# A change to a kernel

A Trainium2 kernel in raw Bass. Each change is traced through the code before it is run; then its result is given, and at the end why.

## The inputs

From the reference program:

~~~python
kernel_name = 'mk_gnn_resnorm_d1_gnn_r16_bf87d7'
_drawn_inputs = setup_inputs
def setup_inputs(seed: int=0):
    np.random.seed(seed)
    _w = jnp.asarray
    def _rec_inputs():
        import jax
        import jax.numpy as jnp
        _gk = jax.random.key(seed)
        x = 0.0002542 + 0.9999 * jax.random.normal(jax.random.fold_in(_gk, 1), (6250, 128), jnp.float32)
        src = jax.random.randint(jax.random.fold_in(_gk, 2), (100000,), 0, 6250, jnp.int32)
        dst = jnp.minimum((6250 * jax.random.uniform(jax.random.fold_in(_gk, 3), (100000,)) ** 2.0).astype(jnp.int32), 99999)
        _o = jnp.argsort(dst, stable=True)
        src = src[_o]
        dst = dst[_o]
        edge_type_4 = jax.random.randint(jax.random.fold_in(_gk, 12), (100000,), 0, 4, jnp.int32)
        return (x, src, dst, edge_type_4)
    x, src, dst, edge_type_4 = _rec_inputs()
    def _L0_gnn_setup():
        import jax, jax.numpy as jnp
        import numpy as np
        N_NODES = 6250
        N_EDGES = 40000
        D = 128
        N_REL = 4
        N_LAYERS = 3
        def _rgcn_conv(x, edge_index, edge_type, W, root, bias):
            src, dst = (edge_index[0], edge_index[1])
            x_src = x[src]
            out = x @ root + bias
            for r in range(N_REL):
                mask = (edge_type == r).astype(x.dtype)
                s = jax.ops.segment_sum(x_src * mask[:, None], dst, num_segments=N_NODES)
                c = jax.ops.segment_sum(mask, dst, num_segments=N_NODES)
                mean = s / jnp.maximum(c, 1.0)[:, None]
                out = out + mean @ W[r]
            return out
        key = jax.random.key(seed)
        k = jax.random.split(key, 6)
        edge_index = jax.random.randint(k[0], (2, N_EDGES), 0, N_NODES, dtype=jnp.int32)
        edge_type = jax.random.randint(k[1], (N_EDGES,), 0, N_REL, dtype=jnp.int32)
        x_init = jax.random.normal(k[2], (N_NODES, D), dtype=jnp.float32)
        scale = 1.0 / np.sqrt(D)
        weights = jax.random.normal(k[3], (N_LAYERS, N_REL, D, D), dtype=jnp.float32) * scale
        roots = jax.random.normal(k[4], (N_LAYERS, D, D), dtype=jnp.float32) * scale
        biases = jax.random.normal(k[5], (N_LAYERS, D), dtype=jnp.float32) * 0.01
        return {'edge_index': edge_index, 'edge_type': edge_type, 'x_init': x_init, 'weights': weights, 'roots': roots, 'biases': biases}
    _L0_gnn_all = _L0_gnn_setup()
    _L0_gnn_in = {k: v for k, v in _L0_gnn_all.items() if k in ('weights', 'roots', 'biases')}
    del _L0_gnn_all
    return {'x': x, 'src': src, 'dst': dst, 'edge_type_4': edge_type_4, 'L0_gnn_weights': _L0_gnn_in['weights'], 'L0_gnn_roots': _L0_gnn_in['roots'], 'L0_gnn_biases': _L0_gnn_in['biases']}
def setup_inputs(seed=0):
    import zlib
    import numpy as np
    out = dict(_drawn_inputs(seed))
    spreads = {}
    factors = {'L0_gnn_biases': 7.639}
    for name, (base, spread) in spreads.items():
        noise = np.random.default_rng([zlib.crc32(name.encode()), seed]).standard_normal(out[name].shape)
        drawn = base * np.exp(spread * noise) if base else spread * noise
        out[name] = jnp.asarray(drawn.astype(out[name].dtype))
    for name, factor in factors.items():
        out[name] = (out[name] * factor).astype(out[name].dtype)
    return out
~~~

## The kernel

This version passes the check below. Parts that the changes do not touch are left out, as marked.

~~~python
import math
import numpy as np
import concourse.bass as bass
import concourse.mybir as mybir
from contextlib import ExitStack
F32 = mybir.dt.float32
I32 = mybir.dt.int32
U8 = mybir.dt.uint8
BF16 = mybir.dt.bfloat16
F16 = mybir.dt.float16
ALU = mybir.AluOpType
ACT = mybir.ActivationFunctionType
AX = mybir.AxisListType
P = 128
D = 128
NR = 4
# ... lines 17 to 23 left out
CH = 7
class Plan:
    def __init__(self, N, E):
        self.N, self.E = N, E
# ... lines 28 to 30 left out
        self.NB = NB = -(-N // P)
        node = lambda g: N * (g / NG) ** 2
        self.need = [max(0, int((node(g) - 96) // P)) for g in range(2 * NP)]
        self.win = []
# ... lines 35 to 45 left out
        self.TH = 4 * g
        self.slot0, n = [], 0
        for _, _, c in self.win:
# ... lines 49 to 51 left out
        last = self.win[-1][0]
# ... lines 53 to 57 left out
        self.chunks = [list(range(a, min(a + CH, NB))) for a in range(0, NB, CH)]
        self.phases, cur = [], []
        for w, (a, b, _) in enumerate(self.win):
# ... lines 61 to 67 left out
    pl = Plan(N, E)
    e = np.arange(P, dtype=np.float32)
    base, cap = [], []
    for w, (_, _, c) in enumerate(pl.win):
# ... lines 72 to 85 left out
def schedule(pl, R):
    gather, land = 1.04, 2.5
    sparse = list(range(pl.G1, pl.NG))
    NS, W, NCH = len(sparse), len(pl.win), len(pl.chunks)
    ntile = [min(4, pl.NT - 4 * g) for g in sparse]
    pieces = [(w, g) for w, (a, b, _) in enumerate(pl.win) for g in range(a, b)]
    layers, pools = [], []
    for li in range(NL):
# ... lines 94 to 104 left out
        dense, NX = [], -(-pl.NB // 4)
        if li:
            dense += [("X", b) for b in range(NX)]
        for w in range(W):
            for k in range(NCH):
                if w == 0 and li == 0:
# ... lines 111 to 116 stand in the diff
        late0 = set(late)
        loaded = 0
        def step_pool():
            nonlocal pool
            n = len(arrive)
            can = n < NS and (n < R or n - R < len(eaten))
            at = max(pool, eaten[n - R] if can and n >= R else 0.0)
            hungry = left and len(recorded) - (left[0][1] > pl.win[left[0][0]][0]) < started + 1
# ... lines 125 to 138 left out
        while True:
# ... lines 140 to 146 left out
            nx = dense[0] if dense else None
            if nx and nx[0] == "C" and li == 0 and loaded <= nx[1]:
                nx = None
# ... lines 150 to 171 left out
            elif nx:
                dense.pop(0)
                items.append(nx)
                if nx[0] == "X":
                    pe += 1.2
# ... lines 177 to 185 stand in the diff
                ahead = []
                if n < len(arrive):
                    ahead.append(arrive[n])
                if li == 0 and loaded in recorded:
                    ahead.append(recorded[loaded])
                if ahead and min(ahead) > pe:
                    pe = min(ahead)
# ... lines 193 to 198 left out
        for w in range(W - 1):
            at, to = items.index(("G", w)), items.index(("C", w + 1, 0))
# ... lines 201 to 205 left out
def rgcn_kernel(nc, x, src, dst, typ, weights, roots, biases, c_ident, c_iota, c_tri, c_col, c_valid, c_need,
                c_most, c_iota16, c_bucket, out):
    N, E = x.shape[0], src.shape[0]
    pl = Plan(N, E)
    NP, NG, NT, NB, NSL, TH = pl.NP, pl.NG, pl.NT, pl.NB, pl.NSL, pl.TH
# ... lines 211 to 213 left out
    R = 12
    NS = 3
    YS = 4
    NO = 6
    AS = 3
# ... lines 219 to 221 left out
    W = len(pl.win)
    NCH = len(pl.chunks)
    NX = -(-NB // 4)
# ... lines 225 to 229 left out
    layers, pools = schedule(pl, R)
# ... lines 231 to 237 left out
    for li, items in enumerate(layers):
        for n, it in enumerate(items):
# ... lines 240 to 260 left out
        last = max([n for n, g in enumerate(sparse) if pl.need[g] <= k])
        return acc_of[li, ("S", last)]
    y_no = {(0, k): k for k in range(NB)}
    for li, items in enumerate(layers):
        for it in items:
# ... lines 266 to 268 left out
    for li, items in enumerate(layers):
        for it in items:
            if it[0] in "SG":
                g_of[li, it] = len(g_uses)
                g_uses.append(("s_acc", acc_of[li, it]))
            elif it[0] == "E":
                g_of[li, it] = len(g_uses)
                g_uses.append(("s_rev", y_no[li + 1, it[1]] + 1))
    chunk_no = {}
    for li, items in enumerate(layers):
        for it in items:
            if it[0] == "C":
# ... lines 281 to 293 stand in the diff
        ps = lambda name, shape: ctx.enter_context(nc.psum_tensor(name, shape, F32))
        sem = lambda name: ctx.enter_context(nc.semaphore(name))
        ctx.enter_context(nc.allow_non_contiguous_dma("the biases, one element a partition"))
        Y = [nc.dram_tensor(f"ytab{i}", [NK, D], F32).ap() for i in range(2)]
        acc_dram = nc.dram_tensor("acc_dram", [(NB + 1) * P, D], F32).ap()
        NC = -(-(NK + P) // P)
        cnt_dram = nc.dram_tensor("cnt_dram", [NC * P, 1], F32).ap()
        cf_dram = nc.dram_tensor("cf_dram", [NP, 2 * NR], F32).ap()
        over = max(b - a for a, b, _ in pl.win) * 512
        rec_dram = nc.dram_tensor("rec_dram", [NSL * P + over, 2], F32).ap()
        a_dram = [nc.dram_tensor(f"a_dram{w}", [P, NB * NR * P], F16).ap() for w in range(W)]
        ident, iota, tri = sb("ident", [P, P]), sb("iota", [P, P]), sb("tri", [P, 2, P])
# ... lines 306 to 312 stand in the diff
        carry = sb("carry", [NR, 2, NP + 2])
        cin = sb("cin", [NP, 2, NR])
        chk = sb("chk", [NP, 8])
        viol = sb("viol", [P, 4])
        basew = sb("basew", [P, W + 1])
        starts = [g for g, _, _ in pl.win] + [pl.G1]
        NF = starts[-1] // 2 + 1
        cfirst = sb("cfirst", [NP, 2, NR])
        cfb = sb("cfb", [P, NF, 2, NR])
        delta = sb("delta", [P, W])
# ... lines 323 to 325 left out
        relc, wc, dstc = sb("relc", [P, NT4]), sb("wc", [P, NT4]), sb("dstc", [P, NT4])
        posc = sb("posc", [P, TH], I32)
        recv = sb("recv", [P, TH, 2])
        B = [sb("node0", [P, NW]), sb("node1", [P, NW])]
        wt = sb("wt", [P, NL, NR, D])
        rt = sb("rt", [P, NL, D])
        bt = sb("bt", [P, NL])
# ... lines 333 to 338 stand in the diff
        tot = V[:, 2 * W * NB:3 * W * NB].rearrange("p (w b) -> p w b", b=NB)
        offs = V[:, 3 * W * NB:4 * W * NB].rearrange("p (w b) -> p w b", b=NB)
        assert 3 * TH + 4 * (NP + 2) <= NS * 4 * P
        sv = S[:].rearrange("p s i c -> p (s i c)")
        blk, tmpi, relw = (sv[:, i * TH:(i + 1) * TH] for i in range(3))
        blk, tmpi = blk.bitcast(I32), tmpi.bitcast(I32)
        rowt = sv[0:NR, 3 * TH:3 * TH + 4 * (NP + 2)].rearrange("r (a b c) -> r a b c", a=2, b=2)
        ms, left = V[:, 0:NR * P], V[:, NR * P:3 * NR * P]
        oh = V[:, NR * P:NR * P + NO * (1 + NR) * P // 2].bitcast(BF16).rearrange("p (v c) -> p v c", v=NO)
        ohs, ohk = oh[:, :, 0:P], oh[:, :, P:(1 + NR) * P]
# ... lines 349 to 351 left out
        rs = sb("rs", [P, 4])
        epst = sb("epst", [P, 1])
        xn = ring[:, 0:NB * P].rearrange("p (k f) -> p k f", f=D)
# ... lines 355 to 361 stand in the diff
        valid, a_idx, a_dstf, a_rel, a_w = (row(i) for i in range(5, 10))
        same_p, same_n, mask, fwd, bwd = row(2), row(3), row(4), row(6), row(7)
        sc = U[:, 10 * RW:10 * RW + scn + 1]
        m8 = U[:, 10 * RW + scn + 1:10 * RW + scn + 1 + -(-scn // 4)].bitcast(U8)
        xs = U[:, 0:xw].bitcast(BF16).rearrange("p (s k f) -> p s k f", s=3, f=D)
        aring = U[:, xw:xw + aw].bitcast(F16).rearrange("p (s i c) -> p s i c", s=AS, c=NR * P)
        cinv = U[:, xw + aw:xw + aw + cw].rearrange("p (w c) -> p w c", c=NR * P)
# ... lines 369 to 371 left out
        psY = [ps("psY0", [P, 512]), ps("psY1", [P, 512])]
        psT = [ps("psT0", [P, 512]), ps("psT1", [P, 512])]
        psD, psB = ps("psD", [P, 512]), ps("psB", [P, 512])
# ... lines 375 to 388 stand in the diff
        dview = dst.rearrange("(a e) -> a e", a=1)
        nxt0 = min(7, NB - 2)
        def node_src(li):
# ... lines 392 to 415 left out
        def a_view(w, k):
            ks = pl.chunks[k]
# ... lines 418 to 422 left out
        def sync_engine(e):
            e.dma_start(ident[:], c_ident).then_inc(q["s_c"], 16)
# ... lines 425 to 431 left out
            e.dma_start(iota[:], c_iota).then_inc(q["s_e0"], 16)
# ... lines 433 to 436 left out
            if nf < NB:
                e.dma_start(xn[0:bw[-1], NB - 1, :], x[nf * P:N, :]).then_inc(q["s_x1"], 16)
# ... lines 439 to 443 left out
            for t, c in ((need_t, c_need), (most_t, c_most), (valid, c_valid), (tri, c_tri),
                         (dumpc, c_col), (iota16, c_iota16)):
                e.dma_start(t if t is valid else t[:], c).then_inc(q["s_e1"], 16)
# ... lines 447 to 451 left out
            e.wait_ge(q["s_rf"], 1)
            e.dma_start(rec_dram[0:NSL * P, :].rearrange("(p c) a -> p (c a)", p=P), recs[:].rearrange("p c a -> p (c a)")).then_inc(q["s_pf"], 16)
# ... lines 454 to 457 left out
        def z_plan():
            total = [0] * NZ
            for b, ks in enumerate(lasts):
                parts = 1 if (bw[ks[-1]] == P or len(ks) == 1) else 2
# ... lines 462 to 467 left out
        def z_parts(ks):
            full = [k for k in ks if bw[k] == P]
            parts = [(0, len(full), P)] if full else []
            if len(full) < len(ks):
                parts.append((len(full), len(ks), bw[ks[-1]]))
            return parts
        def node_rows(t, k0, m, rr):
            if rr == P:
                return t[P * k0:P * (k0 + m), :].rearrange("(k p) f -> p k f", p=P)
            return t[P * k0:P * k0 + rr, :].rearrange("(k p) f -> p k f", k=1)
        def sp_fast(e):
            def load_chunk(li, w, k):
                cc = chunk_no[li, ("C", w, k)]
                e.wait_ge(q["s_dn"], cc - AS + 1)
                e.wait_ge(s_as[cc % AS], 16 * (cc // AS))
                e.dma_start(aring[:, cc % AS, 0:len(pl.chunks[k]), :], a_view(w, k)).then_inc(s_as[cc % AS], 16)
            order = [(w, k) for w in range(W) for k in range(NCH)]
# ... lines 485 to 494 stand in the diff
                    if li == 1:
                        for s in range(AS):
                            e.wait_ge(s_as[s], 16 * len(range(s, W * NCH, AS)))
# ... lines 498 to 500 left out
                def z_load(b):
                    ks = lasts[b]
                    if b >= NZ:
                        e.wait_ge(s_z[b % NZ], z_uses[b - NZ][1])
                    for a, c, rr in z_parts(ks):
                        e.dma_start(zx[0:rr, b % NZ, a:c, :], node_rows(x, ks[a], c - a, rr)).then_inc(s_z[b % NZ], 16)
# ... lines 507 to 510 left out
                for it in items:
                    if it[0] == "R":
                        w = it[1]
                        c = pl.win[w][2]
                        e.wait_ge(s_sc[w], 16 * 4 * (pl.win[w][1] - pl.win[w][0]))
                        lo = pl.slot0[w]
                        e.dma_start(recs[:, lo:lo + NB * c, :].rearrange("p (i c) a -> p i (c a)", c=c),
                                    rec_dram[lo * P:(lo + NB * c) * P, :].rearrange("(i p c) a -> p i (c a)", p=P, c=c)
# ... lines 519 to 527 stand in the diff
                        if li == 0:
                            i = pl.chunks[k][-1]
                            e.wait_ge(q["s_tA"], t_uses[t_of[li, it, i]][1])
                            e.dma_start(a_view(w, k), aring[:, cc % AS, 0:len(pl.chunks[k]), :]).then_inc(s_as[cc % AS], 16)
                        else:
                            at = w * NCH + k + 2
                            if at < len(order):
                                load_chunk(li, *order[at])
                    elif it[0] == "E":
                        store_y(e, li + 1, it[1])
                    elif it[0] == "L":
# ... lines 539 to 541 left out
                        for a, c, rr in z_parts(it[1]):
                            e.dma_start(node_rows(out, it[1][a], c - a, rr), zx[0:rr, b % NZ, a:c, :]).then_inc(s_z[b % NZ], 16)
# ... lines 544 to 556 left out
        for li in range(NL):
# ... lines 558 to 563 left out
        def gather(e, li, s):
# ... lines 565 to 567 left out
            for i, t in enumerate(tiles[sparse[s]]):
                m = rows_of[t]
                at = (n % R) * 512 + i * P
# ... lines 571 to 590 left out
        def pool_part(e, li, what):
# ... lines 592 to 594 left out
            _, w, g = what
            e.wait_ge(q["s_pos"], [i for i, p in enumerate(pl.phases) if w in p][0] + 1)
# ... lines 597 to 605 left out
        def pe_block(e, li, k):
            n = y_no[li, k]
            src_b, _ = node_src(li)
# ... lines 609 to 645 left out
        def tensor_engine(e):
            def xt(k):
# ... lines 648 to 650 left out
                if k == nxt0:
                    e.wait_ge(q["s_x1"], 16 * (1 + (N % P > 0)))
                t_free(e, k)
                e.transpose(psT[k % 2][:, 0:bw[k]], xn[0:bw[k], k, :], ident[0:bw[k], 0:bw[k]]).then_inc(q["s_st"], 1)
# ... lines 655 to 690 left out
        def pe_fast(e):
# ... lines 692 to 695 left out
            for li, items in enumerate(layers):
                src_b, acc_b = node_src(li)
                for pos, it in enumerate(items):
                    if it[0] == "S":
# ... lines 700 to 704 left out
                        for i, t in enumerate(tiles[g]):
                            m = rows_of[t]
                            at = (n % R) * 512 + i * P
# ... lines 708 to 712 left out
                    elif it[0] == "X" and li:
                        u = t_of[li, it]
                        t_free(e, u)
                        ks = range(4 * it[1], min(4 * it[1] + 4, NB))
                        e.wait_ge(q["s_xt"], li * NB)
                        for j, k in enumerate(ks):
                            last = e.transpose(psT[u % 2][0:bw[k], j * D:(j + 1) * D],
                                               src_b[:, P * k:P * k + bw[k]], ident[:])
# ... lines 721 to 726 stand in the diff
                        o = g_bank(e, g_of[li, it])
                        for r in range(NR):
                            last = e.matmul(o, wt[:, li, r, :], ms[:, r * P:(r + 1) * P], start=(r == 0), stop=(r == NR - 1))
                        last.then_inc(q["s_fp"], 1)
                    elif it[0] == "L":
                        e.wait_ge(q["s_acc"], acc_at[li, pos])
                        u = t_of[li, it]
                        t_free(e, u)
                        for j, k in enumerate(it[1]):
                            last = e.transpose(psT[u % 2][0:bw[k], j * D:(j + 1) * D],
                                               acc_b[:, P * k:P * k + bw[k]], ident[:])
                        last.then_inc(q["s_fin"], 1)
        def pe_chunk(e, li, it):
            _, w, kc = it
            cc = chunk_no[li, it]
            slot = cc % AS
            ks = pl.chunks[kc]
# ... lines 744 to 753 stand in the diff
                e.wait_ge(q["s_xw"], ks[-1] // 4 + 1)
            bank = psD if li == 0 else psC[f % 2]
            def dense(i):
                m = bw[i]
# ... lines 758 to 764 stand in the diff
                    last.then_inc(q["s_dn"], 1)
            if li:
                e.wait_ge(s_as[slot], 16 * (cc // AS + 1))
            for i in ks:
                if li == 0:
# ... lines 770 to 779 stand in the diff
                    dense(i)
            if li == 0:
                dense(ks[-1])
        def act_out(e, li, k):
            n = y_no[li, k]
            _, dst_b = node_src(li)
# ... lines 786 to 804 left out
        def act_fast(e):
            first_e = [it for it in layers[0] if it[0] == "E"][0]
            e.wait_ge(q["s_v"], 8 + len(pl.phases))
            e.dma_start(cf_dram, cfirst[:].rearrange("p h r -> p (h r)")).then_inc(q["s_cf"], 16)
            e.wait_ge(q["s_cf"], 16)
            e.dma_start(cfb[:].rearrange("p g h r -> p (g h r)"),
                        cf_dram[0:NF, :].rearrange("(a g) c -> a (g c)", a=1).to_broadcast([P, NF * 2 * NR])
                        ).then_inc(q["s_cf"], 16)
            lb = 0
            for li, items in enumerate(layers):
                started = set()
                if li:
                    e.wait_ge(q["s_xw"], NX)
                for pos, it in enumerate(items):
                    if li == 0 and it == first_e:
                        e.wait_ge(q["s_xw"], NX)
                    if it[0] == "E":
# ... lines 822 to 826 left out
                        for j, k in enumerate(run):
                            e.wait_ge(q["s_acc"], added(li, pos + j))
# ... lines 829 to 833 left out
                    elif it[0] == "X":
                        def first(it):
                            if it not in started:
# ... lines 837 to 839 left out
                                last.then_inc(q["s_xa"], 1)
# ... lines 841 to 844 left out
                        e.wait_ge(q["s_xv"], n + 1)
                        for a, c, rr, o, s_in, t_in in x_parts(e, li, it, None):
                            last = e.activation(o(1), t_in, ACT.Copy)
                        last.then_inc(q["s_xc"], 1)
                    elif it[0] == "C" and li == 0:
                        _, w, kc = it
                        cc = chunk_no[li, it]
                        slot = cc % AS
                        c = pl.win[w][2]
                        if cc == 0:
                            e.wait_ge(q["s_tev"], 4)
                        if cc >= AS:
                            e.wait_ge(s_as[slot], 16 * (cc // AS))
# ... lines 858 to 864 stand in the diff
                        e.wait_ge(q["s_sq"], lb + 1)
                        e.activation(sd[:, 0:m], mv[:, 0:m, 1], ACT.Sqrt, bias=epst[:, 0:1]).then_inc(q["s_sd"], 1)
                        lb += 1
        def x_parts(e, li, it, who):
            b = it[1]
            ks = list(range(4 * b, min(4 * b + 4, NB)))
# ... lines 871 to 879 stand in the diff
            found = []
# ... lines 881 to 887 stand in the diff
                              s_in, t1[0:rr, a * P:c * P]))
            return found
        def vector_engine(e):
            done = [0]
            def link(ins):
                done[0] += 1
                ins.then_inc(q["s_v2"], 1)
                e.wait_ge(q["s_v2"], done[0])
            def ready():
                e.sem_inc(q["s_v"], 1)
            def cols(c, nth):
                e.wait_ge(q["s_tp"], nth + 1)
                cv = c[:].rearrange("p (t q) -> p q t", q=8)
                for hh in range(2):
                    last = e.tensor_copy(cv[:, 4 * hh:4 * hh + 4, :],
                                         psC[hh][:, 0:4 * NP].rearrange("p (q t) -> p q t", q=4))
                last.then_inc(q["s_tev"], 1)
            taken = [0]
            def small_there():
                taken[0] += 1
# ... lines 908 to 914 stand in the diff
            e.memset(mv[:], 1.0)
            e.memset(B[0][:, N:NW], 0.0)
            link(e.memset(B[1][:, N:NW], 0.0))
            e.wait_ge(q["s_e0"], N_E0)
            link(e.scalar_tensor_tensor(a_idx, a_src, float(NR), a_typ, ALU.mult, ALU.add))
# ... lines 920 to 924 left out
            def rank(i):
# ... lines 926 to 934 left out
                before = sc[:, 0:NB * n].rearrange("p (b t) -> p b t", t=n)
# ... lines 936 to 956 left out
                if i == 0:
                    small_there()
                    e.tensor_copy(basew[:], psGR[:, 400:400 + W + 1]).then_inc(q["s_sm"], 1)
# ... lines 960 to 966 left out
                for w in ws:
                    a, b = 4 * pl.win[w][0] - c0, 4 * pl.win[w][1] - c0
                    link(e.tensor_tensor(before[:, :, a:b], before[:, :, a:b],
                                         offs[:, w, :].unsqueeze(2).to_broadcast([P, NB, b - a]), ALU.add))
                link(e.tensor_tensor(before, before, m3, ALU.mult))
                link(e.tensor_reduce(relw[:, c0:c1], sc[:, 0:NB * n].rearrange("p (b t) -> p t b", t=n), AX.X, ALU.add))
                link(e.tensor_copy(posc[:, c0:c1], relw[:, c0:c1]))
                if i == 0:
                    records()
                e.sem_inc(q["s_pos"], 1)
# ... lines 977 to 982 stand in the diff
                link(e.tensor_tensor(delta[:], basew[:, 1:W + 1], basew[:, 0:W], ALU.subtract))
                for w, (a, b, _) in enumerate(pl.win):
                    link(e.tensor_scalar(relw[:, 4 * a:4 * b], dstc[:, 4 * a:4 * b], basew[:, w:w + 1], None, ALU.subtract))
                link(e.scalar_tensor_tensor(recv[:, :, 1], recv[:, :, 1], float(P), relw[:], ALU.mult, ALU.add))
                link(e.tensor_reduce(viol[:, 1:2], relw[:], AX.X, ALU.max))
                link(e.tensor_scalar(viol[:, 1:2], viol[:, 1:2], float(P - 1), None, ALU.is_gt))
# ... lines 989 to 1051 left out
        def dve_fast(e):
            done = [0]
            def link(ins):
                done[0] += 1
                ins.then_inc(q["s_v3"], 1)
                e.wait_ge(q["s_v3"], done[0])
# ... lines 1058 to 1066 left out
            def add(li, it, g, s_part, count):
                _, b = node_src(li)
                v = e.value_load(base_ap[0:1, base_col(g):base_col(g) + 1], min_val=0, max_val=NW - P)
                n = acc_of[li, it]
                e.wait_ge(q["s_rev"], (li + 1) * NB)
                e.wait_ge(q[s_part], count)
                if n > 1:
# ... lines 1074 to 1102 stand in the diff
            def last_stage(b, it):
                ks = it[1]
                z = zx[:, b % NZ]
                u = t_of[NL - 1, it]
                e.wait_ge(q["s_fin"], b + 1)
                e.wait_ge(s_z[b % NZ], z_uses[b][0])
                for a, c, rr in z_parts(ks):
                    last = e.tensor_tensor(z[0:rr, a:c, :], psT[u % 2][0:rr, a * D:c * D].rearrange("p (k f) -> p k f", f=D),
# ... lines 1111 to 1121 left out
            def last_stage2(b, it):
                ks = it[1]
                z = zx[:, b % NZ]
                e.wait_ge(q["s_sd"], b + 1)
                link(e.reciprocal(rs[:, 0:len(ks)], sd[:, 0:len(ks)]))
                for j, k in enumerate(ks):
                    rr = bw[k]
                    last = e.tensor_scalar(z[0:rr, j, :], z[0:rr, j, :], mv[0:rr, j, 0:1], rs[0:rr, j:j + 1],
                                           ALU.subtract, ALU.mult)
# ... lines 1131 to 1137 stand in the diff
                for pos, it in enumerate(items):
                    if pending and it[0] != "C":
                        last_stage2(*pending)
                        pending = None
                    if it[0] == "S":
                        n = li * NSG + it[1]
                        if n + 2 < NN:
                            build(n + 2)
                        if li == 0:
# ... lines 1147 to 1153 stand in the diff
                            if it not in split:
                                split.add(it)
                                m = x_no[li, it]
                                parts = x_parts(e, li, it, "DVE")
                                e.wait_ge(q["s_xa"], m + 1)
                                if m > 1:
                                    e.wait_ge(q["s_xw"], m - 1)
                                for a, c, rr, o, s_in, t_in in parts:
                                    last = e.tensor_tensor(t_in, s_in, o(0), ALU.subtract)
                                last.then_inc(q["s_xv"], 1)
# ... lines 1164 to 1166 left out
                        e.wait_ge(q["s_xv"], n + 1)
                        e.wait_ge(q["s_xc"], n + 1)
                        for a, c, rr, o, s_in, t_in in x_parts(e, li, it, None):
                            last = e.tensor_tensor(o(2), t_in, o(1), ALU.subtract)
                        last.then_inc(q["s_xw"], 1)
                    elif it[0] == "F":
                        w = it[1]
# ... lines 1174 to 1202 stand in the diff
                    elif it[0] == "L":
                        last_stage(lb, it)
                        pending = (lb, it)
                        lb += 1
            if pending:
                last_stage2(*pending)
# ... lines 1209 to 1315 left out
        def general(e, name):
            token = {n: q["t" + n] for n in ("SP", "PE", "ACT", "DVE", "POOL")}
            def emit(items, i, follows):
                for n, item in enumerate(items):
# ... lines 1320 to 1335 left out
                    if dma:
# ... lines 1337 to 1342 left out
                        if to is not None:
                            e.sem_inc(token[to[0]], 1)
                    elif to is not None:
                        ins.then_inc(token[to[0]], 1)
            if name == "DVE":
# ... lines 1348 to 1352 left out
                e.wait_ge(s_sc[0], 16 * 4 * (pl.win[0][1] - pl.win[0][0]))
# ... lines 1354 to 1356 left out
                e.sem_inc(token["DVE"], 1)
# ... lines 1358 to 1365 left out
def kernel(**inputs):
# ... lines 1367 to 1372 left out
    for name, a in given.items():
        arrays[f"in_{name}"] = a
        args.append(nc.dram_tensor(f"in_{name}", a.shape, mybir.dt.from_np(a.dtype), kind="ExternalInput").ap())
# ... lines 1376 to 1379 left out
~~~

## The check

Each version is built for the chip and then run in the instruction-level simulator with its race detector on. The run must end, and the outputs must be finite and agree with the reference within bounds. A version can fail by a data race, a semaphore race, a deadlock, NaN or inf, wrong values, a read of memory that it has not written, or a refusal by the build. The simulator fills memory that was never written with NaN and refuses most reads of bytes that still belong to an earlier tile.

## Change 1, to the kernel above

~~~diff
--- before.py
+++ after.py
@@ -111,6 +111,13 @@
                     got = sum(it[0] == "X" for it in dense)
                     dense += [("X", b) for b in range(got, pl.chunks[k][-1] // 4 + 1)]
                 dense.append(("C", w, k))
+                if li == 0 and k == max(0, NCH - 3):
+                    dense.append(("N", w))
+                if li == 0 and k == max(0, NCH - 2):
+                    if w == 0:
+                        got = sum(it[0] == "X" for it in dense)
+                        dense += [("X", b) for b in range(got, NX)]
+                    dense.append(("M", w))
             dense += [("F", w), ("G", w)]
         started = 0
         done, late = pl.KH, list(range(pl.KH))
@@ -177,9 +184,11 @@
                 elif nx[0] == "C":
                     started = max(started, nx[1] + 1)
                     c = pl.win[nx[1]][2]
-                    pe += len(pl.chunks[nx[2]]) * (0.66 + (0.24 + 0.22 * c if li == 0 else 0))
-                elif nx[0] == "F":
+                    pe += len(pl.chunks[nx[2]]) * (0.66 + (0.08 + 0.22 * c if li == 0 else 0))
+                elif nx[0] in "FM":
                     pe += 0.5
+                elif nx[0] == "N":
+                    pass
                 else:
                     pe += 1.0
             elif n < NS or dense:
@@ -281,13 +290,20 @@
                 chunk_no[li, it] = len(chunk_no)
     x_no = {(li, ("X", b)): li * NX + b for li in range(NL) for b in range(NX)}
     f_no = {(li, ("F", w)): li * W + w for li in range(NL) for w in range(W)}
-    tile_no, v = {}, 0
+    pairs, first_of, of_block = [], {}, {}
     for it in layers[0]:
         if it[0] == "C":
-            for i in pl.chunks[it[2]]:
-                for c in range(pl.win[it[1]][2]):
-                    tile_no[it, i, c] = v
-                    v += 1
+            _, w, k = it
+            a, b, c = pl.win[w]
+            first_of[it] = len(pairs)
+            blocks = pl.chunks[max(0, NCH - 3)][-1] + 1
+            for i in pl.chunks[k]:
+                of_block[w, i] = len(pairs)
+                pairs += [("A", w, i, j) for j in range(c)]
+                n = 4 * (b - a)
+                if i < blocks:
+                    pairs += [("N", w, t, None) for t in range(4 * a + n * i // blocks, 4 * a + n * (i + 1) // blocks)]
+            first_of[it, "end"] = len(pairs)
     ctx = ExitStack()
     with ctx:
         sb = lambda name, shape, dt=F32: ctx.enter_context(nc.sbuf_tensor(name, shape, dt))
@@ -306,7 +322,6 @@
         lower, upper = tri[:, 0, :], tri[:, 1, :]
         dumpc = sb("dumpc", [P, 2])
         iota16 = sb("iota16", [P, NR * P], F16)
-        ones16 = sb("ones16", [P, P], F16)
         onesf = sb("onesf", [P, P])
         need_t, most_t = sb("need_t", [NP, 2]), sb("most_t", [NP, 2])
         ends = sb("ends", [NP, 2, 2, NR])
@@ -333,6 +348,8 @@
         ring = sb("ring", [P, max(R * 512, NB * P)])
         S = sb("S", [P, NS, 4, P])
         yst = sb("yst", [P, YS, NR * D])
+        tmask = sb("tmask", [P, TH, NR], BF16)
+        cn = sb("cn", [NR, P])
         recs = sb("recs", [P, NSL, 2])
         V = sb("V", [P, max(4 * W * NB, NR * P + NO * (1 + NR) * P // 2, 3 * NR * P)])
         bucket = V[:, 0:2 * W * NB].rearrange("p (a b) -> p a b", a=2)
@@ -355,7 +372,7 @@
         zx = yst[:].rearrange("p s (j f) -> p s j f", f=D)
         scn = NB * pl.SCW
         early = 10 * RW + scn + 1 + -(-scn // 4)
-        xw, aw, cw = 3 * NB * P // 2, AS * CH * NR * P // 2, max(W, 8) * NR * P
+        xw, aw, cw = 3 * NB * P // 2, AS * CH * NR * P // 2, W * NR * P
         U = sb("U", [P, max(early, xw + aw + cw)])
         row = lambda i, dt=F32: U[0:NP, i * RW:(i + 1) * RW].bitcast(dt)
         a_dst, a_typ, a_prev, a_next, a_src = (row(i, I32) for i in range(5))
@@ -375,14 +392,14 @@
         psC = [psD, psB]
         names = ("s_e0 s_e1 s_e2 s_c s_x0 s_x1 s_w0 s_w1 s_fill s_v s_tp s_tev s_fl s_br s_small s_sm s_st s_xt "
                  "s_ym s_rm s_yev s_rev s_tA s_tV s_S s_pe s_acc s_fin s_sq s_sd s_no s_v2 s_v3 s_pos s_pf "
-                 "s_rl s_bd s_oh s_dn s_fd s_fp s_xa s_xv s_xl s_dead tSP tPE tACT tDVE tPOOL gd gp s_cf s_rf s_fr s_xc s_xw").split()
+                 "s_rl s_bd s_oh s_dn s_fd s_fp s_xa s_xv s_xl s_dead tSP tPE tACT tDVE tPOOL gd gp s_cf s_rf s_xc s_xw s_n1 s_n2 s_n3").split()
         q = {n: sem(n) for n in names}
         s_ring = [sem(f"s_ring{i}") for i in range(R)]
         s_yd = [sem(f"s_yd{i}") for i in range(YS)]
         s_as = [sem(f"s_as{i}") for i in range(AS)]
         s_z = [sem(f"s_z{i}") for i in range(NZ)]
         s_sc = [sem(f"s_sc{w}") for w in range(W)]
-        s_xs = [sem(f"s_xs{i}") for i in range(8)]
+        s_xs = [sem(f"s_xs{i}") for i in range(W)]
         block = ctx.enter_context(nc.Block())
         base_ap = brow[:].rearrange("a h p -> a (h p)")
         base_col = lambda g: (g % 2) * NP + g // 2
@@ -485,10 +502,10 @@
             def x_load(b):
                 ks = list(range(4 * b, min(4 * b + 4, NB)))
                 for a, c, rr in z_parts(ks):
-                    e.dma_start(cinv[0:rr, b % 8, a * P:c * P].rearrange("p (k f) -> p k f", f=D),
-                                node_rows(x, ks[a], c - a, rr)).then_inc(s_xs[b % 8], 16)
+                    e.dma_start(cinv[0:rr, b % W, a * P:c * P].rearrange("p (k f) -> p k f", f=D),
+                                node_rows(x, ks[a], c - a, rr)).then_inc(s_xs[b % W], 16)
             e.wait_ge(q["s_tev"], 4)
-            for b in range(min(8, NX)):
+            for b in range(min(W, NX)):
                 x_load(b)
             for li, items in enumerate(layers):
                 if li:
@@ -519,9 +536,9 @@
                                     ).then_inc(q["s_rl"], 16)
                         e.wait_ge(q["s_rl"], 16 * (w + 1))
                     elif it[0] == "X" and li == 0:
-                        if it[1] + 8 < NX:
+                        if it[1] + W < NX:
                             e.wait_ge(q["s_xw"], it[1] + 1)
-                            x_load(it[1] + 8)
+                            x_load(it[1] + W)
                     elif it[0] == "C":
                         _, w, k = it
                         cc = chunk_no[li, it]
@@ -721,6 +738,12 @@
                         last.then_inc(q["s_st"], 1)
                     elif it[0] == "C":
                         pe_chunk(e, li, it)
+                    elif it[0] == "M":
+                        e.wait_ge(q["s_n1"], it[1] + 1)
+                        for r in range(NR):
+                            last = e.matmul(psB[:, r * P:(r + 1) * P], ident[0:NR, r:r + 1].to_broadcast([NR, P]), cn[:],
+                                            start=True, stop=True)
+                        last.then_inc(q["s_n2"], 1)
                     elif it[0] == "G":
                         f = f_no[li, ("F", it[1])]
                         e.wait_ge(q["s_fd"], f + 1)
@@ -744,10 +767,7 @@
             c = pl.win[w][2]
             f = f_no[li, ("F", w)]
             if kc == 0:
-                if li == 0:
-                    e.wait_ge(q["s_fr"], f)
-                else:
-                    e.wait_ge(q["s_fd"], f - 1 if f > W + 1 else W)
+                e.wait_ge(q["s_fd"], f if f < W else max(W, f - 1))
                 if li:
                     e.wait_ge(q["s_xw"], NX * (li + 1))
             if f == 0:
@@ -758,7 +778,6 @@
                 a = aring[0:m, slot, i - ks[0], :]
                 if li == 0:
                     e.wait_ge(q["s_tA"], t_uses[t_of[li, it, i]][1])
-                    e.matmul(psB[:], ones16[0:m, :], a, start=(i == 0), stop=(i == NB - 1))
                 for s in range(3):
                     last = e.matmul(bank[:], xs[0:m, s, i, :], a, start=(i == 0 and s == 0), stop=(i == NB - 1 and s == 2))
                 if i == ks[-1]:
@@ -770,10 +789,19 @@
                     u = t_of[li, it, i]
                     t_free(e, u)
                     for j in range(c):
-                        v = tile_no[it, i, j]
+                        v = of_block[w, i] + j
                         e.wait_ge(q["s_oh"], v + 1)
                         e.matmul(psT[u % 2][:], ohs[:, v % NO, :], ohk[:, v % NO, :], start=(j == 0),
                                  stop=(j == c - 1)).then_inc(q["s_bd"], 1)
+                    v = of_block[w, i] + c
+                    if i == 0:
+                        e.wait_ge(q["s_n3"], w)
+                    while v < len(pairs) and pairs[v][0:2] == ("N", w):
+                        t = pairs[v][2]
+                        e.wait_ge(q["s_oh"], v + 1)
+                        e.matmul(psB[0:NR, 0:P], tmask[:, t, :], ohs[:, v % NO, :], start=(t == 4 * pl.win[w][0]),
+                                 stop=(t == 4 * pl.win[w][1] - 1)).then_inc(q["s_bd"], 1)
+                        v += 1
                     if i > ks[0]:
                         dense(i - 1)
                 else:
@@ -858,7 +886,7 @@
                             e.wait_ge(q["s_dn"], cc - AS + 1)
                         for i in pl.chunks[kc]:
                             u = t_of[li, it, i]
-                            e.wait_ge(q["s_bd"], tile_no[it, i, c - 1] + 1)
+                            e.wait_ge(q["s_bd"], of_block[w, i] + c)
                             e.activation(aring[:, slot, i - pl.chunks[kc][0], :], psT[u % 2][:], ACT.Copy).then_inc(q["s_tA"], 1)
                     elif it[0] == "L":
                         m = len(it[1])
@@ -871,9 +899,9 @@
             if who:
                 if li == 0:
                     parts = len(z_parts(ks))
-                    before = sum(len(z_parts(list(range(4 * c, min(4 * c + 4, NB))))) for c in range(b % 8, b, 8))
+                    before = sum(len(z_parts(list(range(4 * c, min(4 * c + 4, NB))))) for c in range(b % W, b, W))
                     e.wait_ge(q["s_tev"], 4)
-                    e.wait_ge(s_xs[b % 8], 16 * (before + parts))
+                    e.wait_ge(s_xs[b % W], 16 * (before + parts))
                 else:
                     e.wait_ge(q["s_st"], NB + (li - 1) * NX + b + 1)
                     e.wait_ge(q["s_dn"], li * W * NCH)
@@ -881,7 +909,7 @@
             t1 = yst[:, b % 2, :] if li == 0 else left[:, (b % 2) * 4 * P:(b % 2 + 1) * 4 * P]
             for a, c, rr in z_parts(ks):
                 if li == 0:
-                    s_in = cinv[0:rr, b % 8, a * P:c * P]
+                    s_in = cinv[0:rr, b % W, a * P:c * P]
                 else:
                     s_in = psT[t_of[li, it] % 2][0:rr, a * P:c * P]
                 found.append((a, c, rr, lambda s, a=a, c=c, rr=rr: xs[0:rr, s, ks[a]:ks[a] + c - a, :].rearrange("p k f -> p (k f)"),
@@ -908,7 +936,6 @@
                 e.wait_ge(q["s_small"], taken[0])
             e.memset(recs[:], -1.0).then_inc(q["s_rf"], 1)
             e.memset(onesf[:], 1.0)
-            e.memset(ones16[:], 1.0)
             e.memset(epst[:], EPS)
             e.memset(carry[:], 0.0)
             e.memset(viol[:], 0.0)
@@ -977,6 +1004,8 @@
             def records():
                 link(e.tensor_scalar(tmpi[:], idxc[:, 0:TH], 3, None, ALU.bitwise_and))
                 link(e.tensor_copy(recv[:, :, 1], tmpi[:]))
+                for r in range(NR):
+                    link(e.tensor_scalar(tmask[:, :, r], tmpi[:], float(r), None, ALU.is_equal))
                 link(e.tensor_scalar(tmpi[:], idxc[:, 0:TH], 2, P - 1, ALU.arith_shift_right, ALU.bitwise_and))
                 link(e.tensor_copy(recv[:, :, 0], tmpi[:]))
                 e.wait_ge(q["s_sm"], 1)
@@ -1074,29 +1103,28 @@
                     e.wait_ge(q["s_acc"], n - 1)
                 w = b[:, bass.ds(v, P)]
                 e.tensor_tensor(w, w, part[g_of[li, it] % 2], ALU.add).then_inc(q["s_acc"], 1)
-            pairs = [(it, i, j) for it in layers[0] if it[0] == "C"
-                     for i in pl.chunks[it[2]] for j in range(pl.win[it[1]][2])]
-            first_of = {}
-            for v, (it, i, j) in enumerate(pairs):
-                first_of.setdefault(it, v)
             built = [0]
             def onehots(upto):
                 while built[0] < min(upto, len(pairs)):
                     v = built[0]
-                    (_, w, kc), i, j = pairs[v]
+                    kind, w, i, j = pairs[v]
                     if v == first_of["C", w, 0]:
                         e.wait_ge(q["s_rl"], 16 * (w + 1))
                     if v >= NO:
                         e.wait_ge(q["s_bd"], v - NO + 1)
-                    at = pl.slot0[w] + i * pl.win[w][2] + j
-                    e.tensor_scalar(ohs[:, v % NO, :], iota16[:, 0:P], recs[:, at, 0:1], None, ALU.is_equal)
-                    e.tensor_scalar(ohk[:, v % NO, :], iota16[:], recs[:, at, 1:2], None, ALU.is_equal).then_inc(q["s_oh"], 1)
+                    if kind == "A":
+                        at = pl.slot0[w] + i * pl.win[w][2] + j
+                        e.tensor_scalar(ohs[:, v % NO, :], iota16[:, 0:P], recs[:, at, 0:1], None, ALU.is_equal)
+                        last = e.tensor_scalar(ohk[:, v % NO, :], iota16[:], recs[:, at, 1:2], None, ALU.is_equal)
+                    else:
+                        last = e.tensor_scalar(ohs[:, v % NO, :], iota16[:, 0:P], basew[:, w:w + 1], dstc[:, i:i + 1],
+                                               ALU.add, ALU.is_equal)
+                    last.then_inc(q["s_oh"], 1)
                     built[0] += 1
             def ahead(pos):
                 for it in layers[0][pos:]:
                     if it[0] == "C":
-                        if it[2]:
-                            onehots(first_of[it] + NO)
+                        onehots(first_of[it] + NO)
                         return
                     if it[0] == "R":
                         return
@@ -1131,7 +1159,9 @@
                 last.then_inc(q["s_no"], 1)
             build(0)
             build(1)
-            lb, pending = 0, None
+            def invert(w):
+                link(e.reciprocal(cinv[:, w, :], cinv[:, w, :]))
+            lb, pending, uninverted = 0, None, None
             y_stored(e, 0)
             for li, items in enumerate(layers):
                 split = set()
@@ -1147,7 +1177,35 @@
                             ahead(pos)
                         add(li, it, sparse[it[1]], "s_pe", n + 1)
                     elif it[0] == "C" and li == 0:
-                        onehots(first_of[it] + len(pl.chunks[it[2]]) * pl.win[it[1]][2])
+                        if uninverted is not None:
+                            onehots((first_of[it] + first_of[it, "end"]) // 2)
+                            invert(uninverted)
+                            uninverted = None
+                        onehots(first_of[it, "end"])
+                    elif it[0] == "N":
+                        w = it[1]
+                        ahead(pos)
+                        e.wait_ge(q["s_bd"], max(v for v, p in enumerate(pairs) if p[0:2] == ("N", w)) + 1)
+                        if w:
+                            e.wait_ge(q["s_n2"], w)
+                        e.tensor_copy(cn[:], psB[0:NR, 0:P]).then_inc(q["s_n1"], 1)
+                    elif it[0] == "M":
+                        w = it[1]
+                        ahead(pos)
+                        e.wait_ge(q["s_xw"], NX)
+                        e.wait_ge(q["s_cf"], 32)
+                        cv = cinv[:, w, :].rearrange("p (r d) -> p r d", r=NR)
+                        for r in range(NR):
+                            g = starts[w + 1]
+                            last = e.tensor_scalar(cv[:, r, :], iota[:], delta[:, w:w + 1],
+                                                   cfb[:, g // 2, g % 2, r:r + 1], ALU.is_equal, ALU.mult)
+                        link(last)
+                        g = starts[w]
+                        link(e.tensor_tensor(cv[:, :, 0], cv[:, :, 0], cfb[:, g // 2, g % 2, :], ALU.max))
+                        e.wait_ge(q["s_n2"], w + 1)
+                        link(e.scalar_tensor_tensor(cinv[:, w, :], psB[:], 1.0, cinv[:, w, :], ALU.max, ALU.max))
+                        e.sem_inc(q["s_n3"], 1)
+                        uninverted = w
                     elif it[0] == "X":
                         n = x_no[li, it]
                         def first(it):
@@ -1174,29 +1232,14 @@
                         f = f_no[li, it]
                         if li == 0:
                             ahead(pos)
-                        if li == 0:
-                            e.wait_ge(q["s_cf"], 32)
-                            cv = cinv[:, w, :].rearrange("p (r d) -> p r d", r=NR)
-                            for r in range(NR):
-                                g = starts[w + 1]
-                                last = e.tensor_scalar(cv[:, r, :], iota[:], delta[:, w:w + 1],
-                                                       cfb[:, g // 2, g % 2, r:r + 1], ALU.is_equal, ALU.mult)
-                            link(last)
-                            g = starts[w]
-                            link(e.tensor_tensor(cv[:, :, 0], cv[:, :, 0], cfb[:, g // 2, g % 2, :], ALU.max))
-                            e.wait_ge(q["s_dn"], chunk_no[li, ("C", w, NCH - 1)] + 1)
-                            if f:
-                                e.wait_ge(q["s_fp"], f)
-                            link(e.scalar_tensor_tensor(cinv[:, w, :], psB[:], 1.0, cinv[:, w, :], ALU.max, ALU.max))
-                            link(e.tensor_copy(ms[:], psD[:]))
-                            e.sem_inc(q["s_fr"], 1)
-                            link(e.reciprocal(cinv[:, w, :], cinv[:, w, :]))
-                            e.tensor_tensor(ms[:], ms[:], cinv[:, w, :], ALU.mult).then_inc(q["s_fd"], 1)
-                        else:
-                            e.wait_ge(q["s_dn"], chunk_no[li, ("C", w, NCH - 1)] + 1)
-                            if f:
-                                e.wait_ge(q["s_fp"], f)
-                            e.tensor_tensor(ms[:], psC[f % 2][:], cinv[:, w, :], ALU.mult).then_inc(q["s_fd"], 1)
+                        if uninverted is not None:
+                            invert(uninverted)
+                            uninverted = None
+                        e.wait_ge(q["s_dn"], chunk_no[li, ("C", w, NCH - 1)] + 1)
+                        if f:
+                            e.wait_ge(q["s_fp"], f)
+                        bank = psD if li == 0 else psC[f % 2]
+                        e.tensor_tensor(ms[:], bank[:], cinv[:, w, :], ALU.mult).then_inc(q["s_fd"], 1)
                     elif it[0] == "G":
                         w = it[1]
                         add(li, it, pl.win[w][0], "s_fp", f_no[li, ("F", w)] + 1)
~~~

### Trace

Step 1. The diff in order.
- schedule: items `("N", w)` after chunk NCH-3 and `("M", w)` after chunk NCH-2. For w=0 the remaining X items come before M. PE cost terms change.
- `pairs`, `first_of` and `of_block` replace `tile_no`, with "N" pairs interleaved between "A" pairs.
- `ones16` goes; `tmask` [P,TH,4] bf16 and `cn` [4,P] fp32 arrive. `cw` becomes W*NR*P.
- Semaphores: `s_fr` out, `s_n1 s_n2 s_n3` in, `s_xs` has W entries. x staging uses `b % W`.
- PE: an M item writes all of psB. The chunk-0 wait moves to `s_fd`. The ones16 matmul goes and N matmuls write psB[0:4,0:128].
- ACT: the `s_bd` threshold becomes `of_block[w, i] + c`.
- DVE: `tmask` in `records()`, a two-kind `onehots`, `ahead` without its `it[2]` guard, `invert`, new N and M items, a shorter F.

Step 2. Item order. N=6250 gives NB=49, CH=7 gives NCH=7, and NX=13. N follows C(w,4) and M follows C(w,5). For w=0, k=5 the X list is filled to 13, and at k=6 `range(13, 48//4+1)` is empty, so no X appears twice. ACT waits for `s_xw` NX at its first E item; could X now come later? No, every X lies before M(0), hence before C(0,6), where the last one had to be already. The hidden item loops are not printed. Those shown test `in "SG"`, "E" and "C", and neither N nor M matches.

Step 3. Do the pair numbers agree between engines? `blocks` = chunks[4][-1]+1 = 35. Block i holds c A pairs, then tiles 4a+n*i//35 up to 4a+n*(i+1)//35. The ends telescope: i=0 starts at 4a, i=34 ends at 4a+n=4b. With n=24, block 0 has no N tile, block 1 has 24*2//35=1, so tile 4a. `start=(t == 4*pl.win[w][0])` fires on the first N matmul wherever it falls. PE takes `v = of_block[w,i]+j`, then walks while `pairs[v][0:2] == ("N", w)`. Each pair raises `s_oh` once on DVE and `s_bd` once on PE. For blocks 35 to 48 the walk is empty. ACT's `of_block[w,i]+c` is exactly the last A matmul of the block.

Step 4. One-hot slots, NO=6. Pair v waits for `s_bd` >= v-5, meaning pair v-6 was consumed. v=6 waits for 1, a middle v=100 for 95, and the last takes the same form. An N pair uses only `ohs` of its slot, so its `ohk` is idle. Matmuls complete in program order, as the Trainium skill's TensorE page states, so a threshold identifies the consumed pair.

Step 5. Is the N content right? `tmask[:, t, r]` = (idxc & 3 == r), taken before `tmpi` is overwritten, each write linked. The one-hot is (iota + basew[w]) == dstc[:, t], with both pointer scalars fp32. `relw` subtracts that same basew from those same columns, so the layout matches. The matmul gives out[r,d] = sum over edges of mask times one-hot: stationary [128,4], moving [128,128], output [4,128]. The summed A blocks gave the same count. Products are 0 or 1 and the sum is fp32, so it is exact. `i` in the N pair is t, matching `tmask[:, t, :]`.

Step 6. The broadcast. The stationary is `ident[0:4, r:r+1].to_broadcast([NR,P])`, fp32, K=4, free step 0, partition dim intact. The moving operand is cn [4,128]. Output row p, column d = cn[r,d]. Columns r*128 on fill the 512-column bank. Each matmul has start=True, which clears bits and not data, per the Trainium skill's PSUM page, so four single matmuls in one bank keep each other's results. The operands start at partition 0. Nothing in this shape conflicts with the printed operand rules; the skill does not forbid a zero step in the stationary.

Step 7. psB hand-offs, since two engines in one bank and quadrant collide. N matmuls, then DVE waits for `s_bd` >= last N + 1 and copies psB[0:4,0:128] to cn, `s_n1`=w+1. PE's M waits for that, writes psB, `s_n2`=w+1. DVE's M waits for it, reads psB in a linked op, then `s_n3`=w+1. PE block 0 of window w+1 waits for `s_n3` >= w+1 before its first N. Does an empty block 0 skip that wait? No, `if i == 0` stands outside the while loop. Between copy and M, PE runs C(w,5), whose blocks 28 to 34 belong to chunk 4 and 35 to 41 to chunk 5. Only the latter run, and they have no N pair. cn is rewritten only after `s_n2` >= w, so the earlier broadcast has read it.

Step 8. psD and layer 1. PE chunk 0 waits for `s_fd` >= f for f<W. F(w) now reads psD directly, and its `s_fd` follows that read. For f=W it waits for W, f=W+1 for W, f=W+2 for W+1, as before. If psB is the bank at f=W, `s_fd`=W comes after F(W-1), which follows the linked read in M(W-1).

Step 9. Deadlock. At C(w,6) DVE builds halfway, inverts, then finishes; PE in that chunk needs one-hots, ACT and the ring. At F(w), `ahead` may build six pairs of C(w+1,0), needing `s_bd` >= its first index: all of C(w,6), which waits for nothing in F(w). The dropped `it[2]` guard lets `s_rl` be waited for early. Can it be waited for before R is reachable? The scan returns on an "R" item first, so R(w+1) must already lie behind; SP reaches it through earlier items only. PE's wait for `s_n3` w needs M(w-1), which is earlier on DVE. M's own wait for `s_n2` needs PE past C(w,5), whose one-hots DVE built at its C item. No cycle appears.

Step 10. cinv as x staging. x_load(b+W) follows `s_xw` >= b+1; thresholds sum the parts of b%W, b%W+W and so on. Block 12 has a single part of 106 rows, counted once. M(0) overwrites slot 0 only after `s_xw` >= 13, when every staged slot has been read. The staging start in U is unchanged. W is not printed; a prefetch of X(b+1) needs a load issued at X(b+1-W), earlier for any W of 2 or more.

Step 11. cinv lifetime. M builds it with the corrections from `cfb` after `s_cf` 32, then max with 1 and the count. `uninverted` is cleared at C(w,6), and F has a fallback, so exactly one reciprocal is taken. Layers 1 and 2 read the inverted slot, with `uninverted` None. The F product uses psD times cinv, ms guarded by `s_fp`.

Step 12. Space and early writes. tmask costs 8*TH bytes, cn 512, ones16 returns 256, and cinv may shrink. The total cannot be formed. Semaphores stay below the 256 on the core, of which some are reserved. `oh` lies over `V`, which ranking used; the first one-hot now may be earlier, but it still follows `s_rl` 16, itself behind the scatters and the ranking on DVE.

Step 13. Weighing. No fault was found. The riskiest new access is the reuse of psB for the counts of the next window while DVE still takes the broadcast, closed by `e.wait_ge(q["s_n3"], w)`. What remains is risk in hidden lines: the SBUF total, item loops that might mishandle N or M, and a first use of V. The forecast is that the version passes.

Verdict before the run: it passes the check (chance of passing: 82 in 100).

### Result

The version passed the check.

## Why change 1 passed

A near version deadlocked:

~~~text
DeadlockException: Deadlock detected!
simulate(): machine quiescent with 7 timeline(s) still parked — deadlock:
  Core 0: DVE waits for an instruction of its own.
  The program has branches, so an instruction said to be still to come may never run.
  Core 0: DVE is stuck at I-22399 (EventSemaphore, just before kernel.py:1197): s_xw (Sem155) is 11 and must be >= 13. DVE I-22423 (TensorTensor, kernel.py:1225) would add 1, but comes 16 instructions after this wait, on the same engine; 27 more instructions would add to it.
[cut]
~~~

From that version to this one:

~~~diff
--- before.py
+++ after.py
@@ -115,4 +115,7 @@
                     dense.append(("N", w))
                 if li == 0 and k == max(0, NCH - 2):
+                    if w == 0:
+                        got = sum(it[0] == "X" for it in dense)
+                        dense += [("X", b) for b in range(got, NX)]
                     dense.append(("M", w))
             dense += [("F", w), ("G", w)]
~~~

The new DVE item M(0) overwrites `cinv[:, 0, :]`, a buffer that also stages x for the layer-0 split. It therefore first executes `e.wait_ge(q["s_xw"], NX)`, with NX = 13. DVE itself raises `s_xw` in its X items, so by program order all 13 must precede M(0).

The older rule adds X items only up to `pl.chunks[k][-1] // 4 + 1`. At k = 5 the last block is 41, giving 11 items. X 11 and X 12 would be added only at k = 6 (48 // 4 + 1 = 13), after M(0). The lines `dense += [("X", b) for b in range(got, NX)]` place them ahead of `dense.append(("M", w))`. At k = 6 the range is then empty, so nothing is repeated.

The near version lacks exactly those lines. Its message matches: DVE is stuck with `s_xw` at 11, needing 13, while I-22423, which would add 1, comes 16 instructions later on the same engine. The rule that decides the case comes from the code and the message: an engine cannot pass a wait whose increments stand behind it in its own stream.

The trace in hindsight. The forecast was right. Step 2 decided it: it found the X list filled to 13 at k = 5 and `range(13, 48//4+1)` empty, so every X precedes M(0). Step 10 named the `s_xw` >= 13 wait that needs this. Step 9, on deadlock, named only M's wait on `s_n2` and not that one, and step 13 ranked psB reuse as riskiest without mention of the X placement, on which the near run failed.



Steps 2 and 12 rested on left-out item loops and an SBUF total that could not be formed. The pass settles both for the check, as it does the doubt over the first use of V. Step 6's zero-step stationary operand is accepted by the build and simulator; on a chip it is not run.

To carry over. When a new item makes an engine wait for a full count that the same engine raises in other scheduled items, count how many of those items the schedule places before it. Here 11 of 13 would have come first without the added fill.
